# A change to a kernel

A Trainium2 kernel in Tile for eight cores. Each change is traced through the code before it is run; then its result is given, and at the end why.

## The inputs

From the reference program:

~~~python
kernel_name = 'mk_xattn_seq_d1_seqx_r4_890192'
~~~

The reference program's inputs, by name, type and shape, before any split over the cores:

~~~text
x: bfloat16 [4, 1024, 256]
ctx_768: bfloat16 [4, 64, 192]
L0_xattn_Wq1: bfloat16 [256, 1024]
L0_xattn_Wk1: bfloat16 [256, 1024]
L0_xattn_Wv1: bfloat16 [256, 1024]
L0_xattn_Wo1: bfloat16 [1024, 256]
L0_xattn_bo1: bfloat16 [256]
L0_xattn_Wq2: bfloat16 [256, 1024]
L0_xattn_Wk2: bfloat16 [192, 1024]
L0_xattn_Wv2: bfloat16 [192, 1024]
L0_xattn_Wo2: bfloat16 [1024, 256]
L0_xattn_bo2: bfloat16 [256]
L0_xattn_Wp: bfloat16 [256, 2048]
L0_xattn_bp: bfloat16 [2048]
L0_xattn_W2: bfloat16 [1024, 256]
L0_xattn_b2: bfloat16 [256]
L0_xattn_g1: bfloat16 [256]
L0_xattn_be1: bfloat16 [256]
L0_xattn_g2: bfloat16 [256]
L0_xattn_be2: bfloat16 [256]
L0_xattn_g3: bfloat16 [256]
L0_xattn_be3: bfloat16 [256]
~~~

## The kernel

This version passes the check below. Parts that the changes do not touch are left out, as marked.

~~~python
from contextlib import contextmanager
import concourse.bass as bass
import concourse.tile as tile
from concourse import mybir
from concourse.libnrt import PhysicalAddress, get_dma_mask_from_physical
from concourse.masks import make_identity
from concourse.kernels.custom_comms.operand import DstId, remote_transfer
BF = mybir.dt.bfloat16
F32 = mybir.dt.float32
ALU = mybir.AluOpType
ACTF = mybir.ActivationFunctionType
POOL = mybir.EngineType.Pool
PRE = "L0_xattn_"
D = 256
HEADS = 16
HP = HEADS // 2
CTXD = 192
NKEY2 = 64
FF = 1024
TOK = 512
EPS = 1e-5
SCALE = 0.125
PIECES = [[0], [1], [2, 3], [4, 5, 6, 7]]
CHUNKS = [(0, 2), (2, 1), (3, 1)]
FILL_BUDGETS = [0.8, 1.25, 1.25]
STEP_US = 1.15
WARM = 12
SAFE_LO, SAFE_HI = 1e-15, 1e15
GROUP = [list(range(8))]
def input_shard_spec():
    return {
        "x": (("core_a", "core_b"), "hbm", None),
        "ctx_768": (("core_a", "core_b"), None, None),
        PRE + "Wq2": (None, "hbm"),
        PRE + "Wk2": (None, "hbm"),
        PRE + "Wv2": (None, "hbm"),
        PRE + "Wo2": ("hbm", None),
    }
class Op:
    def __init__(self, eng, cost, deps, fn, alloc, free, wait, kind):
        self.eng, self.cost, self.deps, self.fn = eng, cost, deps, fn
        self.alloc, self.free, self.wait, self.kind = alloc, free, wait, kind
        self.end = None
class Chain:
    def __init__(self, name, rank):
        self.name, self.rank, self.ops, self.pos = name, rank, [], 0
        self.psum, self.tiles, self.feed_forward = {}, {}, None
    def add(self, eng, cost, deps, fn, alloc=None, free=None, wait=0.0, kind=None):
        op = Op(eng, cost, deps, fn, alloc, free, wait, kind)
        self.ops.append(op)
        return op
    def groups(self):
        while True:
            if self.pos == len(self.ops):
                if self.feed_forward is None:
                    return
                self.feed_forward(False)
            cost = 0.0
            while self.pos < len(self.ops):
                op = self.ops[self.pos]
                if cost and op.wait >= 0 and (op.eng == "PE" or op.wait):
                    break
                if op.kind == "gelu":
# ... lines 64 to 69 left out
                cost += op.cost if op.eng == "PE" else 1e-3
            w = self.ops[self.pos].wait if self.pos < len(self.ops) else 0.0 if self.feed_forward is None else 1.9
            yield cost, w / 1.6
def flat(t):
    v = t[:]
    names = "abc"[:len(t.shape) - 1]
    return v.rearrange("p " + " ".join(names) + " -> p (" + " ".join(names) + ")")
class Kernel:
    def __init__(self, tc, ins, outs):
        self.tc = tc
        self.nc = tc.nc
        self.w = {k[len(PRE):]: v for k, v in ins.items() if k.startswith(PRE)}
        self.x = ins["x"]
        self.ctx = ins["ctx_768"]
        self.out = outs[0]
    def load(self, eng, name, shape, src):
        t = self.cp.tile(shape, BF, name=name)
        eng.dma_start(out=t[:], in_=src)
        return t
    def loads(self):
        nc, w, cp = self.nc, self.w, self.cp
        sp, act = nc.sync, nc.scalar
        self.xt = cp.tile([128, 4, D], BF, name="xt")
        xs = self.x.rearrange("o (t p) d -> p (o t) d", p=128)
        sp.dma_start(out=self.xt[:, 0:2], in_=xs[:, 0:2])
# ... lines 95 to 98 left out
        self.Wk = cp.tile([128, 2, 1024], BF, name="Wk")
        self.Wq = cp.tile([128, 2, 1024], BF, name="Wq")
        self.Wv = cp.tile([128, 2, 1024], BF, name="Wv")
        self.lnp = {}
        def col(eng, nm, n):
            t = cp.tile([128, n], BF, name="c_" + nm)
            eng.dma_start(out=t[:], in_=w[nm].rearrange("(k p) -> p k", p=128))
            if nm[0] == "g" or nm[:2] == "be":
                f = cp.tile([128, n], F32, name="f_" + nm)
                (nc.scalar.copy if nm[-1] == "1" else nc.gpsimd.tensor_copy)(f[:], t[:])
                t = f
            self.lnp[nm] = t
        def row(eng, nm):
            t = cp.tile([128, D], BF, name="r_" + nm)
            eng.dma_start(out=t[:], in_=w[nm][:].partition_broadcast(128))
            self.lnp[nm] = t
        sp.dma_start(out=self.Wk[:, :, 0:256], in_=wk[:, :, 0:256])
# ... lines 116 to 118 left out
        sp.dma_start(out=self.Wv[:, :, 0:256], in_=wv[:, :, 0:256])
        sp.dma_start(out=self.Wk[:, :, 256:1024], in_=wk[:, :, 256:1024])
        sp.dma_start(out=self.Wv[:, :, 256:1024], in_=wv[:, :, 256:1024])
        sp.dma_start(out=self.Wq[:, :, 256:1024], in_=wq[:, :, 256:1024])
        row(sp, "bo1")
        self.col, self.row = col, row
    def gated(self, name, shape, gate):
        t = self.cp.tile(shape, BF, name=name)
        v = t[0:1, 0, 0:1] if len(shape) == 3 else t[0:1, 0:1]
        self.nc.gpsimd.tensor_copy(v, gate)
        return t
    def loads_1(self, gate):
        nc, w = self.nc, self.w
        sp = nc.sync
        self.ctxt = self.gated("ctxt", [64, CTXD], gate)
        sp.dma_start(out=self.ctxt[:], in_=self.ctx.rearrange("o k d -> (o k) d"))
        self.Wk2 = self.gated("Wk2", [128, 2, 512], gate)
        self.Wv2 = self.gated("Wv2", [128, 2, 512], gate)
        for t, s in ((self.Wk2, w["Wk2"]), (self.Wv2, w["Wv2"])):
            nc.gpsimd.memset(t[64:128, 1, :], 0.0)
            sp.dma_start(out=t[:, 0, :], in_=s[0:128, :])
            sp.dma_start(out=t[0:64, 1, :], in_=s[128:192, :])
        self.Wq2 = self.gated("Wq2", [128, 2, 512], gate)
        sp.dma_start(out=self.Wq2[:], in_=w["Wq2"].rearrange("(k p) n -> p k n", p=128))
        nc.gpsimd.tensor_copy(self.Wo2[0][0:1, 0, 0:1], gate)
        sp.dma_start(out=self.Wo2[0][:], in_=w["Wo2"].rearrange("(k p) n -> p k n", p=128))
    def loads_2(self, gate):
        nc, w = self.nc, self.w
        sp = nc.sync
        def big(nm, k, n):
            t = self.gated(nm, [128, k, n], gate)
            sp.dma_start(out=t[:], in_=w[nm].rearrange("(k p) n -> p k n", p=128))
            return t
        self.Wo1 = big("Wo1", 8, D)
        self.row(sp, "bo2")
        self.col(sp, "g2", 2)
        self.col(sp, "be2", 2)
        self.col(sp, "g3", 2)
        self.col(sp, "be3", 2)
        self.col(sp, "bp", 16)
        self.row(sp, "b2")
        self.Wp = big("Wp", 2, 2048)
        self.W2 = big("W2", 8, D)
    def ps(self, shape, dt=F32):
        tag = self.slot
        if tag is None and self.wide and dt == F32:
            self.wide_n += 1
            tag = (None, "S", "O0", None, "S", "O1")[self.wide_n % 6]
        if tag == "S":
            return self.pS.tile(shape, dt, name="S", tag="S", bufs=2)
        if tag in ("O0", "O1"):
            return self.po.tile(shape, dt, name=tag, tag=tag, bufs=1)
        self.gn += 1
        return self.pg.tile(shape, dt, name="g", tag="g", bufs=2)
    def evac(self, dst, src):
        self.ev_n += 1
        if self.early and self.ev_n % 2:
            self.nc.scalar.copy(dst, src)
        else:
            self.nc.vector.tensor_copy(dst, src)
    def ln_stats(self, src):
        nc, wp = self.nc, self.wp
        n = len(src)
        st = wp.tile([128, 2, 6], F32, name="st", bufs=4)
        mv = wp.tile([128, 2, 2], F32, name="mv", bufs=4)
        ve = wp.tile([128, 2], F32, name="ve", bufs=4)
        rs = wp.tile([128, 2], F32, name="rs", bufs=4)
# ... lines 186 to 189 left out
        nc.vector.tensor_scalar(ve[:, 0:n], mv[:, 0:n, 1], EPS, None, ALU.add)
        nc.gpsimd.tensor_tensor(rs[:, 0:n], ve[:, 0:n], self.mhalf[:, 0:n], op=ALU.pow)
        return src, mv, rs
    def ln_norm(self, lst):
        src, mv, rs = lst
        xns = []
        for i, x in enumerate(src):
            xn = self.wp.tile([128, D], BF, name="xn", bufs=4)
            self.nc.vector.tensor_scalar(xn[:], x, mv[:, i, 0:1], rs[:, i:i + 1], ALU.subtract, ALU.mult)
            xns.append(xn)
        return xns
# ... lines 201 to 216 left out
    def q_proj(self, pi):
        nc = self.nc
        for hp in PIECES[pi]:
            c = slice(hp * 128, (hp + 1) * 128)
            p = self.ps([128, TOK])
            for kt in range(2):
                nc.tensor.matmul(p[:], self.Wq[:, kt, c], self.hT[:, kt, :], start=(kt == 0), stop=(kt == 1))
            self.evac(self.QT[:, hp, :], p[:])
            yield 0.53, 0
# ... lines 226 to 256 left out
    def send_piece(self, pi):
        self.send_pair(self.cc.sems[pi], (self.K[pi], self.V[pi]), 2)
# ... lines 259 to 276 left out
    def qk(self, st):
# ... lines 278 to 282 left out
        W = nit * 128
        per = 512 // W
        q0 = c0 * 128
        S = st["S"] = self.pS.tile([128, 2, 512], F32, name="S", tag="S", bufs=2)
# ... lines 287 to 294 left out
    def exp(self, st):
        P = st["P"] = self.wp.tile([128, 2, 512], BF, name="P", bufs=4)
        self.nc.scalar.activation(P[:], st["S"][:], ACTF.Exp, scale=SCALE)
    def av(self, st):
        t, k, nit = st["t"], st["k"], st["nit"]
        nc = self.nc
        P = st["P"]
        W = nit * 128
        per = 512 // W
        if st["u"] == 0:
            self.O = [self.po.tile([128, 4, 65], F32, name=f"O{q}", tag=f"O{q}", bufs=1) for q in range(2)]
        O = self.O
# ... lines 307 to 320 left out
    def unit_out(self, un):
        nc, wp = self.nc, self.wp
        Os = wp.tile([128, 4, 65], F32, name="Os", bufs=3)
        nc.vector.tensor_copy(Os[:], self.O[0][:])
        nc.vector.tensor_tensor(Os[:], Os[:], self.O[1][:], op=ALU.add)
        rl = self.rl[:, un * 4:(un + 1) * 4]
        nc.vector.reciprocal(rl, Os[:, :, 64])
        on = wp.tile([128, 4, 64], BF, name="on", bufs=4)
        eng = nc.vector if un == 15 else nc.gpsimd
        eng.tensor_tensor(on[:], Os[:, :, 0:64], rl.unsqueeze(2).to_broadcast([128, 4, 64]), op=ALU.mult)
        return on
    def oT_chain(self, st, on, oT):
        nc = self.nc
        pt = self.ps([128, 2, 128], BF)
        for i in range(2):
            nc.tensor.transpose(pt[:, i, :], on[:, 2 * i:2 * i + 2, :].rearrange("p h e -> p (h e)"), self.ident[:])
        hp = st["hp"]
        if st["nit"] == 2:
            nc.vector.tensor_copy(oT[:, hp, :], pt[:].rearrange("p i t -> p (i t)"))
        else:
            nc.vector.tensor_copy(oT[:, hp - 1:hp + 1, 0:128], pt[:])
        yield 0.14, 0
    def cross_chain(self):
        nc, cp = self.nc, self.cp
# ... lines 345 to 363 left out
        Wq2T = cp.tile([128, 4, D], BF, name="Wq2T")
# ... lines 365 to 379 left out
        for kt in range(2):
            p = self.ps([128, 4, 128])
            for hp in range(4):
                nc.tensor.matmul(p[:, hp, :], Wq2T[:, hp, kt * 128:(kt + 1) * 128], self.K2b[:, hp, :],
                                 start=True, stop=True)
            nc.vector.tensor_copy(self.A[0][:, kt, :], p[:].rearrange("p j k -> p (j k)"))
            if kt:
                self.send_pair(self.cc.sems[len(PIECES) + 9], (self.A, self.V2, self.Wo2), 3)
            yield 0.27, 0
    def c_ops(self, ti, oT, oi, after=(), safe=False):
        nc, wp = self.nc, self.wp
        oc = slice(oi * 128, (oi + 1) * 128)
        ch = Chain(f"c{ti}", ti)
        add, P = ch.add, ch.psum
        def tile(nm, shape, dt=BF, tag=None):
            tag = f"{tag or nm}_{ti}"
            if tag not in ch.tiles or ch.tiles[tag][0] != nm:
                ch.tiles[tag] = nm, wp.tile(shape, dt, name=tag, tag=tag, bufs=1)
            return ch.tiles[tag][1]
        def norm(x, extra, dep):
            src = {}
            def stats():
                src["l"] = self.ln_stats([x()])
            def scale():
                src["x"] = self.ln_norm(src["l"])
                nc.gpsimd.tensor_tensor(x(), x(), self.lnp[extra][:], op=ALU.add)
            s0 = add("DVE", 0.8, [dep], stats)
            s1 = add("POOL", 0.6, [s0], lambda: None)
            s2 = add("DVE", 0.33, [s1], scale, wait=3.0)
            return src, s2
        def turn(src, gname, bname, hT, dep, lb):
            def mm():
                P["t"] = self.ps([128, 2, 128], BF)
                for kt in range(2):
                    nc.tensor.transpose(P["t"][:, kt, :], src["x"][0][:, kt * 128:(kt + 1) * 128], self.ident[:])
            def ev(kt, act):
                gc, bc = self.lnp[gname][:, kt:kt + 1], self.lnp[bname][:, kt:kt + 1]
                if act and self.wide:
                    nc.scalar.activation(hT()[:, kt, :], P["t"][:, kt, :], ACTF.Identity, bias=bc, scale=gc)
                else:
                    nc.vector.tensor_scalar(hT()[:, kt, :], P["t"][:, kt, :], gc, bc, ALU.mult, ALU.add)
            t = add("PE", 0.15, [dep], mm, alloc=lb, wait=0.9)
            return [add("DVE", 0.26, [t], lambda: ev(0, 0), free=lb),
                    add("ACT", 0.35, [t], lambda: ev(1, 1), free=lb)]
        def x2():
            return tile("x2", [128, D], F32)[:]
        def x3():
            return tile("x3", [128, D], F32)[:]
        def wo1(lo, hi):
            if lo == 0:
                P["a"] = self.ps([128, D])
            for hp in range(lo, hi):
                nc.tensor.matmul(P["a"][:], oT[:, hp, oc], self.Wo1[:, hp, :], start=(hp == 0), stop=(hp == 7))
        a0 = add("PE", 0.8, [], lambda: wo1(0, 6), alloc="a1")
        a1 = add("PE", 0.27, [a0, *after], lambda: wo1(6, 8), wait=-1)
        a2 = add("DVE", 0.35, [a1], lambda: nc.vector.tensor_tensor(x2(), P["a"][:], self.xb[:, ti, :], op=ALU.add),
                 free="a1")
        src, dep = norm(x2, "bo2", a2)
        def h2T():
            return tile("h2T", [128, 2, 128], tag="hT")
        hs = turn(src, "g2", "be2", h2T, dep, "t2")
        def P2():
            return tile("P2", [128, 8, 128], tag="PG")
        def s2(t):
            P[t] = p = self.ps([128, 4, 128])
            for l in range(4):
                for kt in range(2):
                    nc.tensor.matmul(p[:, l, :], self.A[t][:, kt, l * 128:(l + 1) * 128], h2T()[:, kt, :],
                                     start=(kt == 0), stop=(kt == 1))
        def ex(t):
            nc.scalar.activation(P2()[:, t * 4:(t + 1) * 4, :], P[t][:], ACTF.Exp, scale=SCALE)
        if safe:
            e = [add("PE", 1, hs, lambda: self.cross_safe(h2T(), P2()))] * 2
        else:
            e = []
            for t in range(2):
                m = add("PE", 0.53, hs, lambda t=t: s2(t), alloc=t, wait=0 if t else 1.9)
                e.append(add("ACT", 0.48, [m], lambda t=t: ex(t), free=t, kind="exp"))
        def o2():
            return tile("o2", [128, 8, 2, 64])
        def av2(h0, n):
            P[h0 + 8] = p = self.ps([128, 2 * n, 65])
            for j in range(n):
                nc.tensor.matmul(p[:, 2 * j:2 * j + 2, :], P2()[:, h0 + j, :], self.V2[(h0 + j) // 4][:, (h0 + j) % 4],
                                 start=True, stop=True)
        def nrm(h0, n):
            p = P[h0 + 8]
            o = 64 + ti * 16 + 2 * h0
            rl = self.rl[:, o:o + 2 * n]
            nc.vector.reciprocal(rl, p[:, :, 64])
            nc.vector.tensor_tensor(o2()[:, h0:h0 + n].rearrange("p k h e -> p (k h) e"), p[:, :, 0:64],
                                    rl.unsqueeze(2).to_broadcast([128, 2 * n, 64]), op=ALU.mult)
            if h0 == 6 and not safe:
                self.cross_done += 1
                if self.cross_done == 4:
                    self.send_flag()
        os = []
        for h0, n in ((0, 3), (3, 3), (6, 2)):
            m = add("PE", 0.2, e[:1] if h0 == 0 else e, lambda h0=h0, n=n: av2(h0, n), alloc=h0 + 8,
                    wait=0 if h0 else 1.9)
            os.append(add("DVE", 0.62, [m], lambda h0=h0, n=n: nrm(h0, n), free=h0 + 8))
        def o2T():
            return tile("o2T", [128, 8, 128])
        def to2():
            P["o"] = pt = self.ps([128, 8, 128], BF)
            for hp in range(8):
                nc.tensor.transpose(pt[:, hp, :], o2()[:, hp].rearrange("p h e -> p (h e)"), self.ident[:])
        def eo2(g):
            s = slice(g * 4, (g + 1) * 4)
            (nc.scalar.copy if g and self.wide else nc.vector.tensor_copy)(o2T()[:, s], P["o"][:, s])
        m = add("PE", 0.53, os, to2, alloc="o", wait=1.3)
        eo = [add("DVE", 0.35, [m], lambda: eo2(0), free="o"), add("ACT", 0.48, [m], lambda: eo2(1), free="o")]
        def wo2():
            P["a"] = self.ps([128, D])
            for hp in range(8):
                nc.tensor.matmul(P["a"][:], o2T()[:, hp, :], self.Wo2[hp // 4][:, hp % 4, :], start=(hp == 0), stop=(hp == 7))
        m = add("PE", 1.07, eo, wo2, alloc="a2", wait=2.4)
        dep = add("DVE", 0.35, [m], lambda: nc.vector.tensor_tensor(x3(), P["a"][:], x2(), op=ALU.add), free="a2")
        src, dep = norm(x3, "b2", dep)
        def h3T():
            return tile("h3T", [128, 2, 128], tag="hT")
        hs = turn(src, "g3", "be3", h3T, dep, "t3")
        bp = self.lnp["bp"]
        def u():
            return tile("u", [128, 8, 128])
        def gl():
            return tile("gl", [128, 8, 128], tag="PG")
        def ff(f):
            P[f + 20] = p = self.ps([128, 4, 128])
            for l in range(4):
                for kt in range(2):
                    nc.tensor.matmul(p[:, l, :], self.Wp[:, kt, (f + l) * 128:(f + l + 1) * 128], h3T()[:, kt, :],
                                     start=(kt == 0), stop=(kt == 1))
        def gate(t):
            for l in range(4):
                m = t * 4 + l
                nc.scalar.activation(gl()[:, m, :], P[m - l + 28][:, l, :], ACTF.Gelu, bias=bp[:, m + 8:m + 9])
        def glu(t):
            for l in range(4):
                m = t * 4 + l
                nc.vector.scalar_tensor_tensor(u()[:, m, :], P[m - l + 20][:, l, :], bp[:, m:m + 1], gl()[:, m, :],
                                               op0=ALU.add, op1=ALU.mult)
        def bias(dst, t, f):
            nc.vector.tensor_tensor(dst()[:, t * 4:(t + 1) * 4, :], P[f + 20][:],
                                    bp[:, f:f + 4].unsqueeze(2).to_broadcast([128, 4, 128]), op=ALU.add)
        def w2(t):
            if t == 0:
                P["a"] = self.ps([128, D])
            for kt in range(t * 4, t * 4 + 4):
                nc.tensor.matmul(P["a"][:], u()[:, kt, :], self.W2[:, kt, :], start=(kt == 0), stop=(kt == 7))
        def yo():
            y = tile("y", [128, D])
            nc.vector.tensor_tensor(y[:], P["a"][:], x3(), op=ALU.add)
            (self.gather_safe if safe else self.gather)(ti, y)
        def feed_forward(direct):
            ch.feed_forward = None
            us = []
            if direct:
                gs = []
                for t in range(2):
                    m = add("PE", 0.53, hs, lambda t=t: ff(8 + t * 4), alloc=28 + 4 * t)
                    gs.append(add("ACT", 1.0, [m], lambda t=t: gate(t), free=28 + 4 * t, kind="gelu"))
                for t in range(2):
                    m = add("PE", 0.53, hs, lambda t=t: ff(t * 4), alloc=20 + 4 * t)
                    us.append(add("DVE", 1.06, [m, gs[t]], lambda t=t: glu(t), free=20 + 4 * t))
            else:
                ms = []
                for dst, f0 in ((gl, 8), (u, 0)):
                    for t in range(2):
                        f = f0 + t * 4
                        m = add("PE", 0.53, hs, lambda f=f: ff(f), alloc=f + 20, wait=0 if ms else 1.9)
                        ms.append(add("DVE", 0.62, [m], lambda dst=dst, t=t, f=f: bias(dst, t, f), free=f + 20))
                g = add("ACT", 0.95, ms, lambda: nc.scalar.activation(gl()[:], gl()[:], ACTF.Gelu), kind="gelu")
                us = [add("DVE", 0.62, [g], lambda: nc.vector.tensor_tensor(u()[:], gl()[:], u()[:], op=ALU.mult))] * 2
            m0 = add("PE", 0.53, us[:1], lambda: w2(0), alloc="a3")
            m1 = add("PE", 0.53, [m0, us[1]], lambda: w2(1), wait=-1)
            add("DVE", 0.35, [m1], yo, free="a3")
        ch.feed_forward = feed_forward
        return ch
    def gather(self, ti, y):
        nc, cc = self.nc, self.cc
        g = self.gath[ti]
        sem = cc.sems[len(PIECES) + ti]
        inc = cc.remote_dma_broadcast_einops(g[:], y[:], remote_sem=sem, repeat="R p f -> S p R f")
        cc.wait_inc(sem, inc, acquire=[g[:]])
        ov = self.out.rearrange("b n d -> (b n) d").rearrange("(r t p) d -> p r t d", r=8, p=128)
        nc.sync.dma_start(out=ov[:, :, ti, :], in_=g[:])
    def send_flag(self):
        nc, wp, cc = self.nc, self.wp, self.cc
        t = wp.tile([128, 128], F32, name="ok0", bufs=1)
        ok = wp.tile([128, 128], F32, name="ok1", bufs=1)
        fl = wp.tile([128, 2], BF, name="okf", bufs=1)
        nc.vector.tensor_scalar(t[:], self.rl[:], SAFE_LO, None, ALU.is_ge)
        nc.vector.scalar_tensor_tensor(ok[:], self.rl[:], SAFE_HI, t[:], op0=ALU.is_le, op1=ALU.mult)
        low = wp.tile([128, 1], F32, name="okm", bufs=1)
        nc.vector.tensor_reduce(low[:], ok[:], axis=mybir.AxisListType.X, op=ALU.min)
        nc.vector.tensor_scalar(fl[:], low[:].to_broadcast([128, 2]), -1.0, 1.0, ALU.mult, ALU.add)
        sem = cc.sems[len(PIECES) + 4]
        inc = cc.remote_dma_broadcast_einops(self.flags[:], fl[:], remote_sem=sem, repeat="R p f -> S p R f")
        cc.wait_inc(sem, inc, acquire=[self.flags[:]])
    def unsafe(self):
        nc, cp = self.nc, self.cp
        m = cp.tile([1, 1], F32, name="flm")
        i = cp.tile([1, 1], mybir.dt.int32, name="fli")
        nc.gpsimd.tensor_reduce(m[:], self.flags[:].rearrange("p r f -> p (r f)"),
                                axis=mybir.AxisListType.XYZWC, op=ALU.max)
        nc.gpsimd.tensor_copy(i[:], m[:])
        return nc.values_load(i[0:1, 0:1], min_val=0, max_val=1)
    def cross_safe(self, h2T, P2):
        nc, wp = self.nc, self.wp
        S = self.pS.tile([128, 2, 512], F32, name="S", tag="S", bufs=2)
# ... lines 591 to 595 left out
        mx = wp.tile([128, 16], F32, name="mx2", bufs=1)
        nc.vector.tensor_reduce(mx[:], Sv, axis=mybir.AxisListType.X, op=ALU.max)
        Sm = wp.tile([128, 16, 64], F32, name="Sm", bufs=1)
        nc.vector.tensor_tensor(Sm[:], Sv, mx[:].unsqueeze(2).to_broadcast([128, 16, 64]), op=ALU.subtract)
        Pt = wp.tile([128, 1024], BF, name="Pt", bufs=2)
        nc.scalar.activation(Pt[:], Sm[:].rearrange("p h k -> p (h k)"), ACTF.Exp, scale=SCALE)
        pt = self.ps([128, 8, 128], BF)
        for hp in range(8):
            nc.tensor.transpose(pt[:, hp, :], Pt[:, hp * 128:(hp + 1) * 128], self.ident[:])
        nc.vector.tensor_copy(P2[:], pt[:])
    def gather_safe(self, ti, y):
        nc, cc = self.nc, self.cc
        g, sem = self.gsafe[ti], cc.sems[len(PIECES) + 5 + ti]
        inc = cc.remote_dma_broadcast_einops(g[:], y[:], remote_sem=sem, repeat="R p f -> S p R f")
        cc.wait_inc(sem, inc, acquire=[g[:]])
        ov = self.out.rearrange("b n d -> (b n) d").rearrange("(r t p) d -> p r t d", r=8, p=128)
        nc.sync.dma_start(out=ov[:, :, ti, :], in_=g[:])
    def redo(self):
        nc, wp = self.nc, self.wp
        self.wide = False
        for ti in range(4):
            oT = wp.tile([128, 8, 128], BF, name="oTs", bufs=1)
            for hp in range(8):
                pi = next(i for i, p in enumerate(PIECES) if hp in p)
                k = PIECES[pi].index(hp)
                on = wp.tile([128, 2, 64], BF, name="ons", bufs=2)
                for h in range(2):
                    r = slice(h * 64, (h + 1) * 64)
                    S = self.pS.tile([128, 2, 512], F32, name="S", tag="S", bufs=2)
# ... lines 625 to 628 left out
                    mx = wp.tile([128, 1], F32, name="mx", bufs=2)
                    nc.vector.tensor_reduce(mx[:], Sv, axis=mybir.AxisListType.X, op=ALU.max)
                    nc.vector.tensor_scalar(mx[:], mx[:], -SCALE, None, ALU.mult)
                    Pt = wp.tile([128, 1024], BF, name="Pt", bufs=2)
# ... lines 633 to 636 left out
                    PT = wp.tile([128, 8, 128], BF, name="PTs", bufs=2)
                    nc.vector.tensor_copy(PT[:], pt[:])
                    O = self.po.tile([128, 65], F32, name="O0", tag="O0", bufs=1)
# ... lines 640 to 643 left out
                    l = wp.tile([128, 1], F32, name="ls", bufs=2)
                    nc.vector.reciprocal(l[:], O[:, 64:65])
                    nc.vector.tensor_scalar(on[:, h, :], O[:, 0:64], l[:, 0:1], None, ALU.mult)
                pt = self.ps([128, 128], BF)
                nc.tensor.transpose(pt[:], on[:].rearrange("p h e -> p (h e)"), self.ident[:])
                nc.vector.tensor_copy(oT[:, hp, :], pt[:])
            ch = self.c_ops(ti, oT, 0, safe=True)
            ch.feed_forward(True)
            for op in ch.ops:
                op.fn()
    def fill(self, budget):
        spent = 0.0
        self.credit = min(self.credit + budget, 1.5 * budget)
        self.gn = 0
        while self.credit > 0 and (self.wide or self.gn < 2):
            for ch in self.chains:
                if ch[1] <= self.now:
                    break
            else:
                break
            try:
                cost, delay = next(ch[0])
                delay *= 1.6
                spent += cost
                self.credit -= cost
                ch[1] = self.now + delay
            except StopIteration:
                if ch in self.chains:
                    self.chains.remove(ch)
        return spent
    def finish(self, chains):
        free = {"PE": 0.0, "DVE": 0.0, "ACT": 0.0, "POOL": 0.0}
        banks = {"g": [0.0, 0.0], "S": [0.0, 0.0], "O0": [0.0], "O1": [0.0]}
        held, frees, table = {}, {}, "exp"
        for ch in chains:
            if ch.feed_forward:
                ch.feed_forward(True)
            for op in ch.ops:
                if op.free is not None and op.end is None:
                    frees.setdefault((ch.name, op.free), []).append(op)
        left = [(r, ch, [o for o in ch.ops if o.end is None]) for r, ch in enumerate(chains)]
        exps = [o for _, _, ops in left for o in ops if o.kind == "exp"]
        while any(ops for _, _, ops in left):
            best = None
            for r, ch, ops in left:
                for op in ops:
                    if any(d.end is None for d in op.deps):
                        continue
                    if op.kind == "gelu" and any(e.end is None for e in exps):
                        continue
                    t = max([free[op.eng]] + [d.end + (0.17 if d.eng != op.eng else 0.06) for d in op.deps])
                    if op.kind == "gelu" and table == "exp":
                        t = max(t, max([e.end for e in exps] + [0.0]) + 1.3)
                    if op.alloc is not None:
                        bank = min((max(min(v), 0.0), k) for k, v in banks.items() if v) if any(banks.values()) else None
                        if bank is None:
                            continue
                        t = max(t, bank[0])
                    key = (round(t, 2), r)
                    if best is None or key < best[0]:
                        best = key, t, ch, op, ops
            _, t, ch, op, ops = best
            if op.alloc is not None:
                tag = min((min(v), k) for k, v in banks.items() if v)[1]
                banks[tag].remove(min(banks[tag]))
                held[ch.name, op.alloc] = tag
                self.slot = tag
            if op.kind == "gelu":
                table = "gelu"
            op.fn()
            self.slot, self.on_act = None, False
            op.end = free[op.eng] = t + op.cost
            ops.remove(op)
            if op.free is not None:
                k = (ch.name, op.free)
                frees[k].remove(op)
                if not frees[k] and k in held:
                    banks[held.pop(k)].append(op.end + 0.1)
    def drain_chain(self, name):
        for ch in [c for c in self.chains if c[2] == name]:
            for _ in ch[0]:
                pass
            self.chains.remove(ch)
    def run(self):
        tc, nc = self.tc, self.nc
        with tc.sbuf_pool(name="const", bufs=1) as cp, tc.tile_pool(name="dr", bufs=1, space=bass.MemoryType.DRAM) as dp:
            self.cp = cp
            self.flags = cp.tile([128, 8, 2], BF, name="flags")
            self.gsafe = [dp.tile([128, 8, D], BF, name=f"gsafe{ti}") for ti in range(4)]
            self.ident = cp.tile([128, 128], BF, name="ident")
            self.mhalf = cp.tile([128, 4], F32, name="mhalf")
            self.rl = cp.tile([128, 128], F32, name="rl")
            self.hT = cp.tile([128, 2, TOK], BF, name="hT")
            self.QT = cp.tile([128, 8, TOK], BF, name="QT")
            self.xb = cp.tile([128, 4, D], F32, name="xb")
            self.A = [cp.tile([128, 2, 512], BF, name=f"A{o}") for o in "op"]
            self.K2b = cp.tile([128, 4, 128], BF, name="K2b")
            self.V2 = [cp.tile([128, 4, 2, 65], BF, name=f"Vx{o}") for o in "op"]
            self.Wo2 = [cp.tile([128, 4, D], BF, name=f"Wo2{o}") for o in "op"]
            self.ctxT = cp.tile([128, 2, 64], BF, name="ctxT")
            self.ctxTT = cp.tile([128, 2, 128], BF, name="ctxTT")
            self.K, self.V, self.gath = [], [], []
            for pi, hps in enumerate(PIECES):
                n = len(hps)
                self.K.append([cp.tile([128, n, TOK], BF, name=f"K{pi}{o}") for o in "op"])
                self.V.append([cp.tile([128, 4, n * 130], BF, name=f"V{pi}{o}") for o in "op"])
            for ti in range(4):
                self.gath.append(cp.tile([128, 8, D], BF, name=f"gath{ti}"))
            self.loads()
            warm = cp.tile([128, 512], BF, name="warm")
            nc.vector.memset(warm[:], 0.0)
            nc.vector.memset(self.mhalf[:], -0.5)
            make_identity(nc, self.ident[:])
            for pi, hps in enumerate(PIECES):
                nc.gpsimd.memset(
                    self.V[pi][0][:].rearrange("p j (h e) -> p j h e", e=65)[:, :, :, 64:65], 1.0)
            nc.gpsimd.memset(self.K2b[:], 0.0)
            nc.gpsimd.memset(self.V2[0][:], 0.0)
            for h in range(2):
                nc.gpsimd.memset(self.V2[0][h * 64:(h + 1) * 64, :, h, 64:65], 1.0)
            nc.gpsimd.memset(self.ctxT[64:128, 1, :], 0.0)
            nc.gpsimd.memset(self.ctxTT[64:128, 1, :], 0.0)
            outs = [t[1][:] for t in self.K + self.V + [self.A, self.V2, self.Wo2]] + [t[:] for t in self.gath + self.gsafe + [self.flags]]
            with tc.collective(replica_groups=GROUP, sems=len(PIECES) + 10, shared_outs=outs) as cc:
                self.cc = cc
                with self.pools("m"):
                    with tc.manual_schedule(engines={mybir.EngineType.PE, mybir.EngineType.Activation,
                                                     mybir.EngineType.DVE}):
                        self.emit(warm)
                with tc.If(self.unsafe(), preferred_fallthrough_block=False):
                    with self.pools("r"):
                        self.redo()
    @contextmanager
    def pools(self, tag):
        tc = self.tc
        with (
            tc.sbuf_pool(name="work" + tag, bufs=2) as self.wp,
            tc.psum_pool(name="pS" + tag, bufs=2) as self.pS,
            tc.psum_pool(name="pO" + tag, bufs=1) as self.po,
            tc.psum_pool(name="pG" + tag, bufs=2) as self.pg,
        ):
            yield
    def emit(self, warm):
        nc, wp = self.nc, self.wp
        self.now = self.credit = 0.0
        self.early = self.wide = True
        self.slot, self.on_act = None, False
        self.cross_done = 0
        self.ev_n = self.wide_n = self.gn = 0
        pw = self.po.tile([128, 512], F32, name="O0", tag="O0", bufs=1)
        for _ in range(WARM):
            nc.tensor.matmul(pw[:], warm[:, 0:128], warm[:], start=True, stop=True)
        lst = []
        for a in range(2):
# ... lines 798 to 801 left out
        for _ in range(2):
# ... lines 803 to 812 left out
        self.chains = [[self.proj_chain(pi), 0, f"proj{pi}"] for pi in range(len(PIECES))]
        self.drain_chain("proj0")
        self.wide = False
        def front(n):
            if n < len(steps):
                pi = next(i for i, p in enumerate(PIECES) if steps[n]["hp"] in p)
                self.drain_chain(f"proj{pi}")
                self.qk(steps[n])
                self.exp(steps[n])
# ... lines 822 to 827 left out
        for n, st in enumerate(steps):
# ... lines 829 to 835 left out
            if ci not in oT:
                oT[ci] = wp.tile([128, 8, 256], BF, name="oT")
# ... lines 838 to 857 left out
        self.wide = True
# ... lines 859 to 862 left out
    def start_c(self, ci, ch):
        self.drain_chain(f"oT{ci}")
        self.drain_chain("cross")
        yield from ch.groups()
def kernel(tc, ins, outs):
    Kernel(tc, ins, outs).run()
~~~

## The check

Each version is built for the chip and then run in the instruction-level simulator with its race detector on. The run must end, and the outputs must be finite and agree with the reference within bounds. A version can fail by a data race, a semaphore race, a deadlock, NaN or inf, wrong values, a read of memory that it has not written, or a refusal by the build. The simulator fills memory that was never written with NaN and refuses most reads of bytes that still belong to an earlier tile. Tile gives a tile its slot at its first write; tiles of one tag take their slots in the order in which the code first writes them, while other ready work may be reordered; a deadlock over slots is found when the kernel is built.

## Change 1, to the kernel above

~~~diff
--- before.py
+++ after.py
@@ -1,3 +1,4 @@
+import random
 from contextlib import contextmanager
 import concourse.bass as bass
 import concourse.tile as tile
@@ -25,6 +26,8 @@
 FILL_BUDGETS = [0.8, 1.25, 1.25]
 STEP_US = 1.15
 WARM = 12
+TRIALS = 300
+GATHER_US, STORE_US = 1.46, 1.56
 SAFE_LO, SAFE_HI = 1e-15, 1e15
 GROUP = [list(range(8))]
 def input_shard_spec():
@@ -156,6 +159,7 @@
         self.col(sp, "g3", 2)
         self.col(sp, "be3", 2)
         self.col(sp, "bp", 16)
+        sp.dma_start(out=self.bpr[0:4], in_=w["bp"].rearrange("(g l p) -> l g p", l=4, p=128))
         self.row(sp, "b2")
         self.Wp = big("Wp", 2, 2048)
         self.W2 = big("W2", 8, D)
@@ -412,15 +416,14 @@
                 P["t"] = self.ps([128, 2, 128], BF)
                 for kt in range(2):
                     nc.tensor.transpose(P["t"][:, kt, :], src["x"][0][:, kt * 128:(kt + 1) * 128], self.ident[:])
-            def ev(kt, act):
+            def ev(kt):
                 gc, bc = self.lnp[gname][:, kt:kt + 1], self.lnp[bname][:, kt:kt + 1]
-                if act and self.wide:
+                if self.on_act:
                     nc.scalar.activation(hT()[:, kt, :], P["t"][:, kt, :], ACTF.Identity, bias=bc, scale=gc)
                 else:
                     nc.vector.tensor_scalar(hT()[:, kt, :], P["t"][:, kt, :], gc, bc, ALU.mult, ALU.add)
             t = add("PE", 0.15, [dep], mm, alloc=lb, wait=0.9)
-            return [add("DVE", 0.26, [t], lambda: ev(0, 0), free=lb),
-                    add("ACT", 0.35, [t], lambda: ev(1, 1), free=lb)]
+            return [add("ANY", 0.26, [t], lambda: ev(0), free=lb), add("ANY", 0.26, [t], lambda: ev(1), free=lb)]
         def x2():
             return tile("x2", [128, D], F32)[:]
         def x3():
@@ -486,9 +489,9 @@
                 nc.tensor.transpose(pt[:, hp, :], o2()[:, hp].rearrange("p h e -> p (h e)"), self.ident[:])
         def eo2(g):
             s = slice(g * 4, (g + 1) * 4)
-            (nc.scalar.copy if g and self.wide else nc.vector.tensor_copy)(o2T()[:, s], P["o"][:, s])
+            (nc.scalar.copy if self.on_act else nc.vector.tensor_copy)(o2T()[:, s], P["o"][:, s])
         m = add("PE", 0.53, os, to2, alloc="o", wait=1.3)
-        eo = [add("DVE", 0.35, [m], lambda: eo2(0), free="o"), add("ACT", 0.48, [m], lambda: eo2(1), free="o")]
+        eo = [add("ANY", 0.35, [m], lambda: eo2(0), free="o"), add("ANY", 0.35, [m], lambda: eo2(1), free="o")]
         def wo2():
             P["a"] = self.ps([128, D])
             for hp in range(8):
@@ -504,21 +507,20 @@
             return tile("u", [128, 8, 128])
         def gl():
             return tile("gl", [128, 8, 128], tag="PG")
-        def ff(f):
+        def ff(f, biased=False):
             P[f + 20] = p = self.ps([128, 4, 128])
+            if biased:
+                nc.tensor.matmul(p[:].rearrange("p l t -> p (l t)"), self.bpr[:, f // 4, :],
+                                 self.ind[:].rearrange("p l t -> p (l t)"), start=True, stop=False)
             for l in range(4):
                 for kt in range(2):
                     nc.tensor.matmul(p[:, l, :], self.Wp[:, kt, (f + l) * 128:(f + l + 1) * 128], h3T()[:, kt, :],
-                                     start=(kt == 0), stop=(kt == 1))
+                                     start=(kt == 0 and not biased), stop=(kt == 1 and (l == 3 or not biased)))
         def gate(t):
-            for l in range(4):
-                m = t * 4 + l
-                nc.scalar.activation(gl()[:, m, :], P[m - l + 28][:, l, :], ACTF.Gelu, bias=bp[:, m + 8:m + 9])
+            nc.scalar.activation(gl()[:, t * 4:t * 4 + 4, :], P[t * 4 + 28][:], ACTF.Gelu)
         def glu(t):
-            for l in range(4):
-                m = t * 4 + l
-                nc.vector.scalar_tensor_tensor(u()[:, m, :], P[m - l + 20][:, l, :], bp[:, m:m + 1], gl()[:, m, :],
-                                               op0=ALU.add, op1=ALU.mult)
+            nc.vector.tensor_tensor(u()[:, t * 4:t * 4 + 4, :], P[t * 4 + 20][:], gl()[:, t * 4:t * 4 + 4, :],
+                                    op=ALU.mult)
         def bias(dst, t, f):
             nc.vector.tensor_tensor(dst()[:, t * 4:(t + 1) * 4, :], P[f + 20][:],
                                     bp[:, f:f + 4].unsqueeze(2).to_broadcast([128, 4, 128]), op=ALU.add)
@@ -537,11 +539,11 @@
             if direct:
                 gs = []
                 for t in range(2):
-                    m = add("PE", 0.53, hs, lambda t=t: ff(8 + t * 4), alloc=28 + 4 * t)
-                    gs.append(add("ACT", 1.0, [m], lambda t=t: gate(t), free=28 + 4 * t, kind="gelu"))
+                    m = add("PE", 0.75, hs, lambda t=t: ff(8 + t * 4, True), alloc=28 + 4 * t)
+                    gs.append(add("ACT", 0.48, [m], lambda t=t: gate(t), free=28 + 4 * t, kind="gelu"))
                 for t in range(2):
-                    m = add("PE", 0.53, hs, lambda t=t: ff(t * 4), alloc=20 + 4 * t)
-                    us.append(add("DVE", 1.06, [m, gs[t]], lambda t=t: glu(t), free=20 + 4 * t))
+                    m = add("PE", 0.75, hs, lambda t=t: ff(t * 4, True), alloc=20 + 4 * t)
+                    us.append(add("DVE", 0.62, [m, gs[t]], lambda t=t: glu(t), free=20 + 4 * t))
             else:
                 ms = []
                 for dst, f0 in ((gl, 8), (u, 0)):
@@ -553,7 +555,7 @@
                 us = [add("DVE", 0.62, [g], lambda: nc.vector.tensor_tensor(u()[:], gl()[:], u()[:], op=ALU.mult))] * 2
             m0 = add("PE", 0.53, us[:1], lambda: w2(0), alloc="a3")
             m1 = add("PE", 0.53, [m0, us[1]], lambda: w2(1), wait=-1)
-            add("DVE", 0.35, [m1], yo, free="a3")
+            add("DVE", 0.35, [m1], yo, free="a3", kind="y")
         ch.feed_forward = feed_forward
         return ch
     def gather(self, ti, y):
@@ -569,11 +571,12 @@
         t = wp.tile([128, 128], F32, name="ok0", bufs=1)
         ok = wp.tile([128, 128], F32, name="ok1", bufs=1)
         fl = wp.tile([128, 2], BF, name="okf", bufs=1)
-        nc.vector.tensor_scalar(t[:], self.rl[:], SAFE_LO, None, ALU.is_ge)
-        nc.vector.scalar_tensor_tensor(ok[:], self.rl[:], SAFE_HI, t[:], op0=ALU.is_le, op1=ALU.mult)
+        nc.gpsimd.tensor_scalar(t[:], self.rl[:], SAFE_LO, None, ALU.is_ge)
+        nc.gpsimd.tensor_scalar(ok[:], self.rl[:], SAFE_HI, None, ALU.is_le)
+        nc.gpsimd.tensor_tensor(ok[:], ok[:], t[:], op=ALU.mult)
         low = wp.tile([128, 1], F32, name="okm", bufs=1)
         nc.vector.tensor_reduce(low[:], ok[:], axis=mybir.AxisListType.X, op=ALU.min)
-        nc.vector.tensor_scalar(fl[:], low[:].to_broadcast([128, 2]), -1.0, 1.0, ALU.mult, ALU.add)
+        nc.gpsimd.tensor_scalar(fl[:], low[:].to_broadcast([128, 2]), -1.0, 1.0, ALU.mult, ALU.add)
         sem = cc.sems[len(PIECES) + 4]
         inc = cc.remote_dma_broadcast_einops(self.flags[:], fl[:], remote_sem=sem, repeat="R p f -> S p R f")
         cc.wait_inc(sem, inc, acquire=[self.flags[:]])
@@ -672,53 +675,104 @@
                     self.chains.remove(ch)
         return spent
     def finish(self, chains):
-        free = {"PE": 0.0, "DVE": 0.0, "ACT": 0.0, "POOL": 0.0}
-        banks = {"g": [0.0, 0.0], "S": [0.0, 0.0], "O0": [0.0], "O1": [0.0]}
-        held, frees, table = {}, {}, "exp"
-        for ch in chains:
+        ops, home = [], {}
+        for c, ch in enumerate(chains):
             if ch.feed_forward:
                 ch.feed_forward(True)
             for op in ch.ops:
-                if op.free is not None and op.end is None:
-                    frees.setdefault((ch.name, op.free), []).append(op)
-        left = [(r, ch, [o for o in ch.ops if o.end is None]) for r, ch in enumerate(chains)]
-        exps = [o for _, _, ops in left for o in ops if o.kind == "exp"]
-        while any(ops for _, _, ops in left):
-            best = None
-            for r, ch, ops in left:
-                for op in ops:
-                    if any(d.end is None for d in op.deps):
-                        continue
-                    if op.kind == "gelu" and any(e.end is None for e in exps):
-                        continue
-                    t = max([free[op.eng]] + [d.end + (0.17 if d.eng != op.eng else 0.06) for d in op.deps])
-                    if op.kind == "gelu" and table == "exp":
-                        t = max(t, max([e.end for e in exps] + [0.0]) + 1.3)
+                if op.end is None:
+                    home[id(op)] = len(ops)
+                    ops.append((c, op))
+        deps = [[home[id(d)] for d in op.deps if d.end is None] for _, op in ops]
+        outs = [[] for _ in ops]
+        for i, ds in enumerate(deps):
+            for d in ds:
+                outs[d].append(i)
+        tail = [0.0] * len(ops)
+        for i in sorted(range(len(ops)), key=lambda i: -i):
+            tail[i] = ops[i][1].cost + max([tail[o] + 0.15 for o in outs[i]] + [0.0])
+        frees = {}
+        for c, op in ops:
+            if op.free is not None:
+                frees[c, op.free] = frees.get((c, op.free), 0) + 1
+        held = {}
+        best = None
+        for trial in range(TRIALS):
+            rng = random.Random(trial)
+            shift = [rng.uniform(-6, 6) for _ in chains]
+            prio = [tail[i] + shift[ops[i][0]] + rng.uniform(-1.5, 1.5) for i in range(len(ops))]
+            got = self.model(ops, deps, outs, frees, prio)
+            if got and (best is None or got[0] < best[0]):
+                best = got
+        for i, eng, tag in best[1]:
+            self.slot, self.on_act = tag, eng == "ACT"
+            ops[i][1].fn()
+            ops[i][1].end = 0.0
+        self.slot, self.on_act = None, False
+    @staticmethod
+    def model(ops, deps, outs, frees, prio):
+        free = {"PE": 0.0, "DVE": 0.0, "ACT": 0.0, "POOL": 0.0}
+        banks = [(0.0, t) for t in ("O0", "O1", "S", "S", "g", "g")]
+        frees, held = dict(frees), {}
+        table = "exp"
+        end, by = [0.0] * len(ops), [None] * len(ops)
+        need = [len(d) for d in deps]
+        ready = [i for i, n in enumerate(need) if n == 0]
+        seq, ys = [], []
+        while ready:
+            cand = []
+            for i in ready:
+                c, op = ops[i]
+                if op.alloc is not None and not banks:
+                    continue
+                for eng in (("DVE", "ACT") if op.eng == "ANY" else (op.eng,)):
+                    t = free[eng]
+                    for d in deps[i]:
+                        t = max(t, end[d] + (0.17 if by[d] != eng else 0.0 if eng == "PE" else 0.12))
                     if op.alloc is not None:
-                        bank = min((max(min(v), 0.0), k) for k, v in banks.items() if v) if any(banks.values()) else None
-                        if bank is None:
-                            continue
-                        t = max(t, bank[0])
-                    key = (round(t, 2), r)
-                    if best is None or key < best[0]:
-                        best = key, t, ch, op, ops
-            _, t, ch, op, ops = best
+                        t = max(t, min(banks)[0])
+                    cost = op.cost
+                    if eng == "ACT" and op.eng == "ANY":
+                        cost += 0.11
+                    if op.kind in ("exp", "gelu") and op.kind != table:
+                        cost += 1.3
+                    cand.append((t + cost, t, eng, i))
+            if not cand:
+                return None
+            first = min(cand)
+            _, j = max((prio[v[3]], -k) for k, v in enumerate(cand) if v[2] == first[2] and v[1] < first[0])
+            e, t, eng, i = cand[-j]
+            c, op = ops[i]
+            if op.eng == "ANY":
+                e, t, eng, i = min(v for v in cand if v[3] == i)
+            tag = None
             if op.alloc is not None:
-                tag = min((min(v), k) for k, v in banks.items() if v)[1]
-                banks[tag].remove(min(banks[tag]))
-                held[ch.name, op.alloc] = tag
-                self.slot = tag
-            if op.kind == "gelu":
-                table = "gelu"
-            op.fn()
-            self.slot, self.on_act = None, False
-            op.end = free[op.eng] = t + op.cost
-            ops.remove(op)
+                bank = min(banks)
+                banks.remove(bank)
+                tag = held[c, op.alloc] = bank[1]
+            if op.kind in ("exp", "gelu"):
+                table = op.kind
+            if op.kind == "y":
+                ys.append(e)
+            end[i], by[i], free[eng] = e, eng, e
+            seq.append((i, eng, tag))
+            ready.remove(i)
+            for o in outs[i]:
+                need[o] -= 1
+                if need[o] == 0:
+                    ready.append(o)
             if op.free is not None:
-                k = (ch.name, op.free)
-                frees[k].remove(op)
-                if not frees[k] and k in held:
-                    banks[held.pop(k)].append(op.end + 0.1)
+                frees[c, op.free] -= 1
+                if not frees[c, op.free] and (c, op.free) in held:
+                    banks.append((e + 0.1, held.pop((c, op.free))))
+        jobs = sorted((y + 0.8, 0) for y in ys)
+        t = 0.0
+        while jobs:
+            at, store = jobs.pop(0)
+            t = max(t, at) + (STORE_US if store else GATHER_US)
+            if not store:
+                jobs = sorted(jobs + [(t + 2.0, 1)])
+        return t + 0.02 * sum(ys), seq
     def drain_chain(self, name):
         for ch in [c for c in self.chains if c[2] == name]:
             for _ in ch[0]:
@@ -732,6 +786,8 @@
             self.gsafe = [dp.tile([128, 8, D], BF, name=f"gsafe{ti}") for ti in range(4)]
             self.ident = cp.tile([128, 128], BF, name="ident")
             self.mhalf = cp.tile([128, 4], F32, name="mhalf")
+            self.ind = cp.tile([128, 4, 128], BF, name="ind")
+            self.bpr = cp.tile([128, 4, 128], BF, name="bpr")
             self.rl = cp.tile([128, 128], F32, name="rl")
             self.hT = cp.tile([128, 2, TOK], BF, name="hT")
             self.QT = cp.tile([128, 8, TOK], BF, name="QT")
@@ -761,6 +817,8 @@
             nc.gpsimd.memset(self.V2[0][:], 0.0)
             for h in range(2):
                 nc.gpsimd.memset(self.V2[0][h * 64:(h + 1) * 64, :, h, 64:65], 1.0)
+            nc.gpsimd.memset(self.bpr[:], 0.0)
+            nc.gpsimd.tensor_copy(self.ind[:], self.ident[:, 0:4].unsqueeze(2).to_broadcast([128, 4, 128]))
             nc.gpsimd.memset(self.ctxT[64:128, 1, :], 0.0)
             nc.gpsimd.memset(self.ctxTT[64:128, 1, :], 0.0)
             outs = [t[1][:] for t in self.K + self.V + [self.A, self.V2, self.Wo2]] + [t[:] for t in self.gath + self.gsafe + [self.flags]]
~~~

### Trace

1. The diff, hunk by hunk.
 - `random`, `TRIALS`, `GATHER_US`, `STORE_US`: build-time Python only.
 - `loads_2`: a DMA into `bpr[0:4]`, source `bp` viewed as (l, g, p).
 - `turn`, `eo2`: the two evacuations become "ANY" ops, with the engine chosen by `self.on_act`.
 - `ff`: an optional K=128, N=512 bias matmul opens the bank. `gate` and `glu` become one instruction per bank.
 - `send_flag`: the compares and the flag move to GpSimd, reading all of `rl` [128,128].
 - `finish`/`model`: a randomised list scheduler replaces the deterministic greedy one. It uses six PSUM slots: O0, O1, S, S, g, g.
 - `run`: new `ind` and `bpr`, bf16 [128,4,128], 1 KiB each per partition, with a memset and a copy.

2. Who writes `ind` and `bpr`? `ind` copies `ident[:, 0:4]` after `make_identity`, so ind[k,l,t] is 1 for k = l < 4 and 0 elsewhere. `bpr` is zeroed on all 128 partitions, then rows 0..3 come by DMA. The memset stands in `run` before `emit`, which contains the load calls, and Tile orders the overlapping writes. Both operands are therefore fully written, under those names, before the first `ff`.

3. Are the bias values right? bpr[l,g,p] = bp[(4g+l)*128+p]. The product gives out[p, l*128+t] = bpr[l, f//4, p]. For f=8, g=2 and column l uses bp chunk 8+l; for f=4, g=1 and chunks 4..7. These match `Wp` columns `(f + l) * 128` and the former `bp[:, m + 8:m + 9]`. Shapes are lhsT [128,128], rhs [128,512], output 2 KiB, one bank.

4. Does accumulation survive? The bias matmul has `start=True` over the whole bank. The Trainium skill's PSUM page says such a matmul clears the bank's bits and sets those of its columns, and that a matmul without the flag adds where the bit is set. The eight later matmuls all carry `start=False` when biased, so each adds. `stop` is set only at l=3, kt=1; the same page says that flag has no observable effect. The sums are right. `gate` reads P[28] and P[32], `glu` P[20] and P[24], exactly the keys that `ff` stores.

5. Is the non-direct path consistent? `groups` calls `feed_forward(False)`, whose `ff(f)` is unbiased and whose `bias` adds `bp` afterwards. In `redo`, `feed_forward(True)` uses the biased form with no second bias. No double addition.

6. Does `on_act` carry a stale value? `emit` sets False, and `finish` sets it per op and ends with False. In `groups` and `redo` the branch falls to VectorE. A ScalarE Identity with column scale and bias, and a ScalarE copy out of PSUM, are legal. Two evacuations of one bank on two engines are a collision risk, which Tile's same-bank serialisation closes.

7. Can the new schedule deadlock over slots? `model` takes a bank from `banks` and appends it only once every free op of that allocation is in `seq`. Each reallocation therefore follows its releasing reads in code order. Two g and two S entries match `bufs=2`, O0 and O1 match `bufs=1`. An empty `banks` drops the candidate, and `None` discards the trial. Dependencies gate `ready`, so no op precedes its inputs named in `deps`. No cycle follows.

8. Are tiles sharing a tag safe? `gl` takes over `P2`'s tag, and `h3T` takes `h2T`'s. The path to `ff` runs through `x3`, `wo2`, `to2`, all `nrm` and all `av2`, so the last old reads precede the new first write.

9. `send_flag` operands: GpSimd reads SBUF `rl`, `t`, `ok`, `low`; none is PSUM. `fl` is is-safe negated plus one, as before. The in-place product on `ok` has the same pattern on both sides. The operations close, but who guarantees that `rl` is full?

10. `rl` columns: units write 0..63, and chain ti writes 64+16ti .. 64+16ti+15 in three `nrm` calls: h0=0 (6 columns), 3 (6 columns), 6 (4 columns). The trigger is `if h0 == 6 and not safe`, counted to 4. No op dependency links `nrm(6)` to `nrm(0)` or `nrm(3)`: `add("DVE", 0.62, [m], ...)` depends only on its own `av2`. No printed line initialises `rl`; emit's left-out lines cannot be judged.

11. What ordered them before? The greedy loop kept the first op of the list on an equal key. `av2(3)` and `av2(6)` become ready together, so 3 went first on the PE, and its `nrm` was ready earlier on VectorE. Thus 6 came last in every chain. `groups` also follows list order.

12. What orders them now? Selection is `max((prio[v[3]], -k) ...)` among same-engine candidates whose start is below the earliest end. The three `nrm` of a chain have equal `tail` (0.62 plus the same `to2` tail) and equal `shift`, and differ only in `rng.uniform(-1.5, 1.5)`. Take c3 in `finish` with `ex(0)` first: `av2(0)` runs, then `ex(1)` releases 3 and 6 together. Each `av2` costs 0.2 and `nrm(0)` 0.62, so both later `nrm` can be waiting when VectorE frees. A higher jitter on 6 puts it before 3.

13. Consequence in that order: if c3 supplies the fourth `nrm(6)`, `send_flag` is issued inside it. With ti=3 it reads columns 64+48+6 = 118..123 before `nrm(3)` writes them. Tile makes the later write wait for this read, so it cannot save it; the bytes were never written. The seed is fixed per trial, but the winner of 300 cannot be formed by hand. The score sees only y times, so nothing in it favours the safe order. If 6 happens to be last, the read is complete.

14. Space: 2 KiB per partition of growth. The full total cannot be formed, since tiles in left-out lines count too.

15. Weighing: the bias matmul, slots and engine choices close. The one open fault is the unlinked `nrm(6)` trigger: roughly even odds that the winning trial leaves part of `rl` unwritten at `send_flag`. The forecast leans to a read of unwritten memory; if the chosen order is safe, the version should pass, with that read its riskiest access, closed only by the drawn order.

Verdict before the run: it reads memory that it has not written, or goes out of bounds (chance of passing: 45 in 100).

### Result

The version read memory that it had not written, or went out of bounds.

~~~text
concourse.bass_interp.WorkerFailure: Worker process crashed during simulation: 1 (exit code 1), 2 (exit code 1), 5 (exit code 1), 6 (exit code 1), 7 (exit code 1), 8 (exit code 1)
Worker 1 raised RuntimeError: Attempt to read data for sbuf tensor rl_108 (id: 11) accessed memory that's partially uninitialized
(The other workers' errors are in this exception's `raised`, and on stderr.)
~~~

## Trying a fix

Steps 10 to 13 found it: the message's partially uninitialized `rl_108` is `self.rl`, read whole by `send_flag`, which the fourth `nrm(6)` triggers. The trigger must count all twelve `nrm` calls; counting leaves the new scheduler's order free, where added op dependencies would restrict it.

~~~diff
--- before.py
+++ after.py
@@ -473,7 +473,7 @@
             nc.vector.tensor_tensor(o2()[:, h0:h0 + n].rearrange("p k h e -> p (k h) e"), p[:, :, 0:64],
                                     rl.unsqueeze(2).to_broadcast([128, 2 * n, 64]), op=ALU.mult)
-            if h0 == 6 and not safe:
+            if not safe:
                 self.cross_done += 1
-                if self.cross_done == 4:
+                if self.cross_done == 12:
                     self.send_flag()
         os = []
~~~

Four chains times three `nrm` calls give twelve counts, each after its own `reciprocal`, so the twelfth follows the writes of columns 64 to 127 in any order. Columns 0 to 63 come from the units, likely all issued before the last chain reaches `nrm`. The chosen schedule and the space are unchanged, so the slots that already built should still build. A left-out use of `cross_done`, or a later fault in the biased matmuls hidden so far, remains a small risk. Chance of passing: 84 in 100.

The patched version passed the check.

The pass confirms that firing the flag on the twelfth `nrm` leaves no unwritten column of `rl` in its read; the patched version was not run on a chip. The patch cures the fault and adds no op dependency, so it gives up nothing of the change; the flag may only be issued later. That the units' columns 0 to 63 precede it rested partly on left-out lines, marked likely, and the run bears it out.

## Why change 1 failed

Tile orders accesses as the code issues them: a read issued before a write makes the write wait, and never the reverse. A trigger that stands for several writes must therefore be issued after all of them. Before the change, the old `finish` kept list order on equal keys and put `nrm` of 6 last in each chain. The rule comes from the code and the result.

A chip would read leftover bytes as reciprocals of sums: the safety flag could be raised wrongly, or miss an unsafe late value (not run).

The trace in hindsight. Steps 9 to 13 decided it and hold: the trigger on `h0 == 6`, the absent dependency and the jittered choice. Step 13 left open whether the winning trial has the bad order; the result settles that it does, though not for which chain. Step 10 left open whether emit's left-out lines initialise `rl`; the message rules out a full fill. The patched version keeps the bias matmul, the slot model and the engine choice, so its pass agrees with steps 2 to 8 in the simulator.

To carry over. When a scheduler that kept list order is replaced by one with random priorities, check every trigger that counts one op as the last of its group: each write it stands for needs a dependency or its own count.
